# A change to a kernel

A Trainium2 kernel in Tile. Each change is traced through the code before it is run; then its result is given, and at the end why.

## The reference

~~~python
import numpy as np
import jax
import jax.numpy as jnp
def _softmax(x, axis=-1):
    return jax.nn.softmax(x, axis=axis)
def _gelu(x):
    return jax.nn.gelu(x, approximate=True)
def _silu(x):
    return jax.nn.silu(x)
def _sigmoid(x):
    return jax.nn.sigmoid(x)
def _layernorm(x, axis=-1, eps=1e-05):
    m = jnp.mean(x, axis=axis, keepdims=True)
    v = jnp.var(x, axis=axis, keepdims=True)
    return (x - m) / jnp.sqrt(v + eps)
def _scatter_add(tgt, idx, src, axis=0):
    return tgt.at[idx].add(src)
def _segment_sum(src, seg, n):
    return jax.ops.segment_sum(src, seg, n)
kernel_name = 'mk_cond_resid_d2_seqx_r2_4a87ed'
def setup_inputs(seed: int=0):
    np.random.seed(seed)
    _w = jnp.asarray
    def _rec_inputs():
        import jax
        import jax.numpy as jnp
        _rk = jax.random.key(seed)
        x = -0.000125 + 0.9999 * jax.random.normal(jax.random.fold_in(_rk, 1), (4, 1024, 512), jnp.float32)
        _lenS = 1024 - jax.random.randint(jax.random.fold_in(_rk, 7), (4,), 0, max(1, 1024 // 4) + 1, jnp.int32)
        _lenS2 = 1024 - jax.random.randint(jax.random.fold_in(_rk, 8), (4,), 0, max(1, 1024 // 4) + 1, jnp.int32)
        cond_1024 = 0.00513981 + 1.0024 * jax.random.normal(jax.random.fold_in(_rk, 11), (4, 512), jnp.float32)
        return (x, cond_1024)
    x, cond_1024 = _rec_inputs()
    def _L0_cond_setup():
        import jax, jax.numpy as jnp
        import numpy as np
        IN_FEATURES = 512
        OUT_FEATURES = 512
        BATCH = 32
        SEQ = 512
        EPS = 1e-08
        key = jax.random.key(seed)
        k1, k2, k3 = jax.random.split(key, 3)
        Efou = jax.random.normal(k1, (BATCH, SEQ, IN_FEATURES), dtype=jnp.float32)
        y = jax.random.normal(k2, (BATCH, IN_FEATURES), dtype=jnp.float32)
        weight = jax.random.normal(k3, (IN_FEATURES, OUT_FEATURES), dtype=jnp.float32)
        return {'Efou': Efou, 'y': y, 'weight': weight}
    _L0_cond_all = _L0_cond_setup()
    _L0_cond_in = {k: v for k, v in _L0_cond_all.items() if k in ('weight',)}
    del _L0_cond_all
    def _L1_cond_setup():
        import jax, jax.numpy as jnp
        import numpy as np
        D, HS, HE, E, K = (512, 1024, 512, 8, 2)
        B, T = (4, 512)
        N_SHARED = 1
        key = jax.random.key(seed)
        ks = jax.random.split(key, 9)
        g = lambda k, shape, s: jax.random.normal(k, shape, jnp.float32) * s
        return {'x': g(ks[0], (B, T, D), 1.0), 't_emb': g(ks[1], (B, D), 1.0), 'router_W': g(ks[2], (2 * D, E), 0.01), 'router_bias': jnp.zeros((E,), jnp.float32), 'w1': g(ks[3], (D, HS), 0.02), 'w3': g(ks[4], (D, HS), 0.02), 'w2': g(ks[5], (HS, D), 0.02), 'W1e': g(ks[6], (E, D, HE), 0.02), 'W2e': g(ks[7], (E, HE, D), 0.02)}
    _L1_cond_all = _L1_cond_setup()
    _L1_cond_in = {k: v for k, v in _L1_cond_all.items() if k in ('router_W', 'router_bias', 'w1', 'w3', 'w2', 'W1e', 'W2e')}
    del _L1_cond_all
    return {'x': x, 'cond_1024': cond_1024, 'L0_cond_weight': _L0_cond_in['weight'], 'L1_cond_router_W': _L1_cond_in['router_W'], 'L1_cond_router_bias': _L1_cond_in['router_bias'], 'L1_cond_w1': _L1_cond_in['w1'], 'L1_cond_w3': _L1_cond_in['w3'], 'L1_cond_w2': _L1_cond_in['w2'], 'L1_cond_W1e': _L1_cond_in['W1e'], 'L1_cond_W2e': _L1_cond_in['W2e']}
def reference(x, cond_1024, L0_cond_weight, L1_cond_router_W, L1_cond_router_bias, L1_cond_w1, L1_cond_w3, L1_cond_w2, L1_cond_W1e, L1_cond_W2e):
    import jax
    import jax.numpy as jnp
    def _L0_cond_ref(Efou, y, weight):
        import jax, jax.numpy as jnp
        import numpy as np
        IN_FEATURES = 512
        OUT_FEATURES = 512
        BATCH = 32
        SEQ = 512
        EPS = 1e-08
        scale = 1.0 / np.sqrt(np.float32(weight.shape[0]))
        ys = y * scale
        d = jax.lax.rsqrt(jnp.einsum('bi,io->bo', ys * ys, weight * weight) + EPS)
        out = jnp.einsum('bsi,io->bso', Efou * ys[:, None, :], weight) * d[:, None, :]
        return out
    def _L1_cond_ref(x, t_emb, router_W, router_bias, w1, w3, w2, W1e, W2e):
        import jax, jax.numpy as jnp
        import numpy as np
        D, HS, HE, E, K = (512, 1024, 512, 8, 2)
        B, T = (4, 512)
        N_SHARED = 1
        Bb, Tt, C = x.shape
        xf = x.reshape(-1, C)
        tf = jnp.broadcast_to(t_emb[:, None, :], (Bb, Tt, C)).reshape(-1, C)
        N = xf.shape[0]
        shared = jax.nn.silu(xf @ w1) * (xf @ w3) @ w2
        s = jax.nn.sigmoid((jnp.concatenate([xf, tf], axis=-1) @ router_W).astype(jnp.float32))
        sel_scores = s + router_bias
        _, topk_idx = jax.lax.top_k(sel_scores, K)
        s_sel = jnp.take_along_axis(s, topk_idx, axis=1)
        denom = s_sel.sum(axis=1, keepdims=True)
        gates = jnp.where(denom > 1e-09, s_sel / (denom + 1e-09), 1.0 / K).astype(x.dtype)
        combine = jnp.zeros((N, E), x.dtype).at[jnp.arange(N)[:, None], topk_idx].add(gates)
        h = jax.nn.gelu(jnp.einsum('nc,ech->enh', xf, W1e), approximate=False)
        y = jnp.einsum('enh,ehc->enc', h, W2e)
        routed = jnp.einsum('ne,enc->nc', combine, y)
        return ((shared + routed) / (N_SHARED + K)).reshape(Bb, Tt, C)
    x = x + _L0_cond_ref(x, cond_1024, L0_cond_weight)
    x = x + _L1_cond_ref(x, cond_1024, L1_cond_router_W, L1_cond_router_bias, L1_cond_w1, L1_cond_w3, L1_cond_w2, L1_cond_W1e, L1_cond_W2e)
    return x
_drawn_inputs = setup_inputs
def setup_inputs(seed=0):
    import zlib
    import numpy as np
    out = dict(_drawn_inputs(seed))
    spreads = {'L1_cond_router_bias': (0.0, 0.769)}
    factors = {'L1_cond_router_W': 19.985}
    for name, (base, spread) in spreads.items():
        noise = np.random.default_rng([zlib.crc32(name.encode()), seed]).standard_normal(out[name].shape)
        drawn = base * np.exp(spread * noise) if base else spread * noise
        out[name] = jnp.asarray(drawn.astype(out[name].dtype))
    for name, factor in factors.items():
        out[name] = (out[name] * factor).astype(out[name].dtype)
    return out
~~~

## The kernel

This version passes the check below.

~~~python
import math
from contextlib import ExitStack
import concourse.bass as bass
import concourse.tile as tile
from concourse import mybir
from concourse._compat import with_exitstack
from concourse.bass import ds, ts
from concourse.masks import make_identity
FP = mybir.dt.float32
AF = mybir.ActivationFunctionType
ALU = mybir.AluOpType
AX = mybir.AxisListType
P = 128
TB = 512
EPS = 1e-8
DENOM_MIN = 1e-9
LOWEST = -3.0e38
@with_exitstack
def kernel_body(
    ctx: ExitStack,
    tc: tile.TileContext,
    x: bass.AP,
    cond: bass.AP,
    w0: bass.AP,
    router_w: bass.AP,
    router_bias: bass.AP,
    w1: bass.AP,
    w3: bass.AP,
    w2: bass.AP,
    w1e: bass.AP,
    w2e: bass.AP,
    out: bass.AP,
):
    nc = tc.nc
    B, S, D = x.shape
    HS = w1.shape[1]
    E, _, HE = w1e.shape
    KC = D // P
    NB = B * S // TB
    NS = TB // P
    BPB = S // TB
    NHALF = HS // HE
    HC = HE // P
    scale = 1.0 / math.sqrt(D)
    third = 1.0 / 3.0
    x_r = x.rearrange("b (c s p) d -> (b c) p s d", s=NS, p=P)
    out_r = out.rearrange("b (c s p) d -> (b c) p s d", s=NS, p=P)
    const = ctx.enter_context(tc.tile_pool(name="const", bufs=1))
    resid = ctx.enter_context(tc.tile_pool(name="resid", bufs=1))
    wpool = ctx.enter_context(tc.tile_pool(name="wpool", bufs=2))
    hpool = ctx.enter_context(tc.tile_pool(name="hpool", bufs=2))
    tmp = ctx.enter_context(tc.tile_pool(name="tmp", bufs=2))
    ps_a = ctx.enter_context(tc.tile_pool(name="ps_a", bufs=4, space=bass.MemoryType.PSUM))
    ps_b = ctx.enter_context(tc.tile_pool(name="ps_b", bufs=4, space=bass.MemoryType.PSUM))
    def bank_a(name):
        return ps_a.tile([P, TB], FP, tag="a", name=name)
    def bank_b(name):
        return ps_b.tile([P, TB], FP, tag="b", name=name)
    cond_sb = const.tile([B, D], FP, name="cond_sb")
    nc.sync.dma_start(out=cond_sb, in_=cond)
    w0_sb = wpool.tile([P, KC, D], FP, tag="w3", name="w0_sb")
    nc.sync.dma_start(out=w0_sb, in_=w0.rearrange("(k p) o -> p k o", p=P))
    rw_sb = const.tile([P, 2 * KC, E], FP, name="rw_sb")
    nc.sync.dma_start(out=rw_sb, in_=router_w.rearrange("(k p) e -> p k e", p=P))
    bias_sb = const.tile([P, E], FP, name="bias_sb")
    nc.sync.dma_start(out=bias_sb, in_=router_bias.partition_broadcast(P))
    acc, xT = [], []
    for blk in range(NB):
        a = resid.tile([P, NS, D], FP, tag=f"acc{blk}", name=f"acc{blk}")
        nc.gpsimd.dma_start(out=a, in_=x_r[blk])
        acc.append(a)
        xT.append(resid.tile([P, KC, TB], FP, tag=f"xT{blk}", name=f"xT{blk}"))
    def load_unit(u):
        wa = wpool.tile([P, KC, HE], FP, tag="wa", name=f"wa{u}")
        wb = wpool.tile([P, HC, D], FP, tag="wb", name=f"wb{u}")
        wg = None
        if u < NHALF:
            wg = wpool.tile([P, KC, HE], FP, tag="w3", name=f"wg{u}")
            cols = ts(u, HE)
            first, second = w1[:, cols], w2[cols, :]
            nc.sync.dma_start(out=wg, in_=w3[:, cols].rearrange("(k p) h -> p k h", p=P))
        else:
            first, second = w1e[u - NHALF], w2e[u - NHALF]
        nc.sync.dma_start(out=wa, in_=first.rearrange("(k p) h -> p k h", p=P))
        nc.sync.dma_start(out=wb, in_=second.rearrange("(k p) d -> p k d", p=P))
        return wa, wg, wb
    ident = const.tile([P, P], FP, name="ident")
    make_identity(nc, ident)
    falling = const.tile([P, NB * NS, E], FP, name="falling")
    for e in range(E):
        nc.gpsimd.memset(falling[:, :, e : e + 1], float(E - e))
    condT = const.tile([P, KC, B], FP, name="condT")
    ysT = const.tile([P, KC, B], FP, name="ysT")
    ys2 = const.tile([P, KC, B], FP, name="ys2")
    pc = bank_b("pc")
    for k in range(KC):
        nc.tensor.transpose(pc[:, ds(k * B, B)], cond_sb[:, ts(k, P)], ident[:B, :B])
    nc.vector.tensor_copy(condT, pc[:, : KC * B].rearrange("p (k b) -> p k b", b=B))
    nc.vector.tensor_scalar(ysT, condT, scale, None, ALU.mult)
    nc.vector.tensor_tensor(ys2, ysT, ysT, ALU.mult)
    w0sq = hpool.tile([P, KC, D], FP, tag="h", name="w0sq")
    nc.vector.tensor_tensor(w0sq, w0_sb, w0_sb, ALU.mult)
    pd = bank_b("pd")
    for oc in range(KC):
        for k in range(KC):
            nc.tensor.matmul(
                pd[:, ds(oc * B, B)],
                lhsT=w0sq[:, k, ts(oc, P)],
                rhs=ys2[:, k, :],
                start=(k == 0),
                stop=(k == KC - 1),
            )
    var = const.tile([P, KC * B], FP, name="var")
    dmod = const.tile([P, KC * B], FP, name="dmod")
    newt = const.tile([P, KC * B], FP, name="newt")
    nc.vector.tensor_scalar(var, pd[:, : KC * B], EPS, None, ALU.add)
    nc.scalar.activation(newt, var, AF.Sqrt)
    nc.vector.reciprocal(dmod, newt)
    nc.vector.tensor_tensor(newt, dmod, dmod, ALU.mult)
    nc.vector.tensor_tensor(newt, newt, var, ALU.mult)
    nc.vector.tensor_scalar(newt, newt, -0.5, 1.5, ALU.mult, ALU.add)
    nc.vector.tensor_tensor(dmod, dmod, newt, ALU.mult)
    condB = hpool.tile([P, KC, B, P], FP, tag="h", name="condB")
    for k in range(KC):
        nc.vector.tensor_copy(condB[:, k], condT[:, k, :].unsqueeze(2).to_broadcast([P, B, P]))
    pt = bank_b("pt")
    for b in range(B):
        for k in range(KC):
            nc.tensor.matmul(
                pt[:, ds(b * E, E)],
                lhsT=condB[:, k, b, :],
                rhs=rw_sb[:, KC + k, :],
                start=(k == 0),
                stop=(k == KC - 1),
            )
    t_logit = const.tile([P, B, E], FP, name="t_logit")
    nc.vector.tensor_copy(t_logit, pt[:, : B * E].rearrange("p (b e) -> p b e", e=E))
    score = const.tile([P, NB * NS, E], FP, name="score")
    def modulated(b):
        wm = hpool.tile([P, KC, D], FP, tag="h", name=f"wm{b}")
        for k in range(KC):
            nc.vector.tensor_scalar(wm[:, k, :], w0_sb[:, k, :], ysT[:, k, b : b + 1], None, ALU.mult)
        return wm
    def x_transpose(blk):
        for k in range(KC):
            pb = bank_b(f"pxt{blk}_{k}")
            for s in range(NS):
                nc.tensor.transpose(pb[:, ts(s, P)], acc[blk][:, s, ts(k, P)], ident)
            nc.scalar.copy(xT[blk][:, k, :], pb)
    def linear(blk, wm):
        b = blk // BPB
        pas = []
        for oc in range(KC):
            pa = bank_a(f"pl{blk}_{oc}")
            for k in range(KC):
                nc.tensor.matmul(
                    pa,
                    lhsT=wm[:, k, ts(oc, P)],
                    rhs=xT[blk][:, k, :],
                    start=(k == 0),
                    stop=(k == KC - 1),
                )
            pas.append(pa)
        for oc in range(KC):
            nc.vector.scalar_tensor_tensor(
                xT[blk][:, oc, :],
                pas[oc],
                dmod[:, ds(oc * B + b, 1)],
                xT[blk][:, oc, :],
                ALU.mult,
                ALU.add,
            )
    def route_and_turn(blk):
        b = blk // BPB
        pr = bank_b(f"pr{blk}")
        for s in range(NS):
            for k in range(KC):
                nc.tensor.matmul(
                    pr[:, ds(s * E, E)],
                    lhsT=xT[blk][:, k, ts(s, P)],
                    rhs=rw_sb[:, k, :],
                    start=(k == 0),
                    stop=(k == KC - 1),
                )
        logit = tmp.tile([P, NS, E], FP, tag="logit", name=f"logit{blk}")
        nc.vector.tensor_tensor(
            logit,
            pr[:, : NS * E].rearrange("p (s e) -> p s e", e=E),
            t_logit[:, b : b + 1, :].to_broadcast([P, NS, E]),
            ALU.add,
        )
        nc.scalar.activation(score[:, ts(blk, NS), :], logit, AF.Sigmoid)
        for s in range(NS):
            pb = bank_b(f"px1{blk}_{s}")
            for k in range(KC):
                nc.tensor.transpose(pb[:, ts(k, P)], xT[blk][:, k, ts(s, P)], ident)
            nc.scalar.copy(acc[blk][:, s, :], pb)
    units = [load_unit(0)]
    wm = modulated(0)
    x_transpose(0)
    for blk in range(NB):
        linear(blk, wm)
        if blk + 1 < NB:
            x_transpose(blk + 1)
            if (blk + 1) % BPB == 0:
                wm = modulated((blk + 1) // BPB)
        route_and_turn(blk)
    NT = NB * NS
    sel = const.tile([P, NT, E], FP, name="sel")
    hit = const.tile([P, NT, E], FP, name="hit")
    one = const.tile([P, NT, E], FP, name="one")
    two = const.tile([P, NT, E], FP, name="two")
    gate = const.tile([P, NT, E], FP, name="gate")
    top = const.tile([P, NT], FP, name="top")
    den = const.tile([P, NT], FP, name="den")
    live = const.tile([P, NT], FP, name="live")
    def wide(v):
        return v.unsqueeze(2).to_broadcast([P, NT, E])
    def pick(onehot):
        nc.vector.tensor_reduce(top, sel, AX.X, ALU.max)
        nc.vector.tensor_tensor(hit, sel, wide(top), ALU.is_equal)
        nc.vector.tensor_tensor(hit, hit, falling, ALU.mult)
        nc.vector.tensor_reduce(top, hit, AX.X, ALU.max)
        nc.vector.tensor_tensor(onehot, falling, wide(top), ALU.is_equal)
    def gates():
        nc.vector.tensor_tensor(
            sel, score, bias_sb.unsqueeze(1).to_broadcast([P, NT, E]), ALU.add
        )
        pick(one)
        nc.vector.scalar_tensor_tensor(sel, one, LOWEST, sel, ALU.mult, ALU.add)
        pick(two)
        nc.vector.tensor_tensor(one, one, two, ALU.add)
        nc.vector.tensor_tensor(two, one, score, ALU.mult)
        nc.vector.tensor_reduce(den, two, AX.X, ALU.add)
        nc.vector.tensor_scalar(live, den, DENOM_MIN, None, ALU.is_gt)
        nc.vector.tensor_scalar(den, den, DENOM_MIN, None, ALU.add)
        nc.vector.reciprocal(top, den)
        nc.vector.tensor_tensor(top, top, live, ALU.mult)
        nc.vector.tensor_scalar(live, live, -0.5, 0.5, ALU.mult, ALU.add)
        nc.vector.tensor_tensor(gate, two, wide(top), ALU.mult)
        nc.vector.tensor_tensor(one, one, wide(live), ALU.mult)
        nc.vector.tensor_tensor(gate, gate, one, ALU.add)
        nc.vector.tensor_scalar(gate, gate, third, None, ALU.mult)
    def first_products(w, blk, name):
        ps = bank_a(name)
        for k in range(KC):
            nc.tensor.matmul(
                ps, lhsT=w[0][:, k, ts(w[1], P)], rhs=xT[blk][:, k, :], start=(k == 0), stop=(k == KC - 1)
            )
        return ps
    def stage1(u, blk):
        wa, wg, _ = units[u]
        h = hpool.tile([P, HC, TB], FP, tag="h", name=f"h{u}_{blk}")
        for hc in range(HC):
            p1 = first_products((wa, hc), blk, f"p1_{u}_{blk}_{hc}")
            if wg is None:
                nc.scalar.activation(h[:, hc, :], p1, AF.Gelu)
            else:
                p3 = first_products((wg, hc), blk, f"p3_{u}_{blk}_{hc}")
                act = tmp.tile([P, TB], FP, tag="act", name=f"act{u}_{blk}_{hc}")
                nc.scalar.activation(act, p1, AF.Silu)
                nc.vector.tensor_tensor(h[:, hc, :], act, p3, ALU.mult)
        return h
    def stage2(u, blk, h):
        wb = units[u][2]
        for s in range(NS):
            py = bank_b(f"py_{u}_{blk}_{s}")
            for hc in range(HC):
                nc.tensor.matmul(
                    py, lhsT=h[:, hc, ts(s, P)], rhs=wb[:, hc, :], start=(hc == 0), stop=(hc == HC - 1)
                )
            t = blk * NS + s
            weight = third if u < NHALF else gate[:, t, u - NHALF : u - NHALF + 1]
            nc.vector.scalar_tensor_tensor(
                acc[blk][:, s, :], py, weight, acc[blk][:, s, :], ALU.mult, ALU.add
            )
            if u == NHALF + E - 1:
                nc.sync.dma_start(out=out_r[blk][:, s, :], in_=acc[blk][:, s, :])
    jobs = [(u, blk) for u in range(NHALF + E) for blk in range(NB)]
    h = stage1(*jobs[0])
    gates()
    for i, (u, blk) in enumerate(jobs):
        if blk == 0 and u + 1 < NHALF + E:
            units.append(load_unit(u + 1))
        ahead = stage1(*jobs[i + 1]) if i + 1 < len(jobs) else None
        stage2(u, blk, h)
        h = ahead
_INS = [
    "x",
    "cond_1024",
    "L0_cond_weight",
    "L1_cond_router_W",
    "L1_cond_router_bias",
    "L1_cond_w1",
    "L1_cond_w3",
    "L1_cond_w2",
    "L1_cond_W1e",
    "L1_cond_W2e",
]
_OUTS = [((4, 1024, 512), "float32")]
def kernel(**inputs):
    import numpy as _np
    import concourse.bacc as _bacc
    import concourse.tile as _tile
    from concourse import mybir as _mybir
    from concourse.bass_utils import run_bass_kernel_spmd as _run
    nc = _bacc.Bacc("TRN2", target_bir_lowering=False, num_devices=1)
    arrays, args = {}, []
    for name in _INS:
        a = _np.ascontiguousarray(inputs[name])
        arrays[f"in_{name}_dram"] = a
        args.append(nc.dram_tensor(f"in_{name}_dram", a.shape, _mybir.dt.from_np(a.dtype), kind="ExternalInput").ap())
    for i, (shape, dtype) in enumerate(_OUTS):
        dt = _mybir.dt.from_np(_np.dtype(dtype))
        args.append(nc.dram_tensor(f"out_{i}_dram", shape, dt, kind="ExternalOutput").ap())
    with _tile.TileContext(nc) as tc:
        kernel_body(tc, *args)
    r = _run(nc, [arrays], core_ids=[0])
    got = tuple(r.results[0][f"out_{i}_dram"] for i in range(len(_OUTS)))
    return got[0]
~~~

## The check

Each version is built for the chip and then run in the instruction-level simulator with its race detector on. The run must end, and the outputs must be finite and agree with the reference within bounds. A version can fail by a data race, a semaphore race, a deadlock, NaN or inf, wrong values, a read of memory that it has not written, or a refusal by the build. The simulator fills memory that was never written with NaN and refuses most reads of bytes that still belong to an earlier tile. Tile gives a tile its slot at its first write; tiles of one tag take their slots in the order in which the code first writes them, while other ready work may be reordered; a deadlock over slots is found when the kernel is built.

## Change 1, to the kernel above

~~~diff
--- before.py
+++ after.py
@@ -5,16 +5,20 @@
 from concourse import mybir
 from concourse._compat import with_exitstack
 from concourse.bass import ds, ts
-from concourse.masks import make_identity
 FP = mybir.dt.float32
+I32 = mybir.dt.int32
+U32 = mybir.dt.uint32
 AF = mybir.ActivationFunctionType
 ALU = mybir.AluOpType
 AX = mybir.AxisListType
 P = 128
+Q = 32
 TB = 512
+GS = 256
 EPS = 1e-8
 DENOM_MIN = 1e-9
 LOWEST = -3.0e38
+TAIL = 2
 @with_exitstack
 def kernel_body(
     ctx: ExitStack,
@@ -35,256 +39,480 @@
     B, S, D = x.shape
     HS = w1.shape[1]
     E, _, HE = w1e.shape
+    N = B * S
     KC = D // P
-    NB = B * S // TB
+    NB = N // TB
     NS = TB // P
+    NT = N // P
     BPB = S // TB
-    NHALF = HS // HE
+    HSC = HS // P
     HC = HE // P
+    SUB = GS // P
+    NSLOT = 2 * N // GS + E - 1
+    ROWS = NSLOT * GS
     scale = 1.0 / math.sqrt(D)
     third = 1.0 / 3.0
-    x_r = x.rearrange("b (c s p) d -> (b c) p s d", s=NS, p=P)
-    out_r = out.rearrange("b (c s p) d -> (b c) p s d", s=NS, p=P)
+    x_f = x.rearrange("b s d -> (b s) d")
+    out_f = out.rearrange("b s d -> (b s) d")
     const = ctx.enter_context(tc.tile_pool(name="const", bufs=1))
-    resid = ctx.enter_context(tc.tile_pool(name="resid", bufs=1))
-    wpool = ctx.enter_context(tc.tile_pool(name="wpool", bufs=2))
-    hpool = ctx.enter_context(tc.tile_pool(name="hpool", bufs=2))
-    tmp = ctx.enter_context(tc.tile_pool(name="tmp", bufs=2))
+    big = ctx.enter_context(tc.tile_pool(name="big", bufs=NB))
+    shw = ctx.enter_context(tc.tile_pool(name="shw", bufs=1))
+    dram = ctx.enter_context(tc.tile_pool(name="dram", bufs=1, space=bass.MemoryType.DRAM))
     ps_a = ctx.enter_context(tc.tile_pool(name="ps_a", bufs=4, space=bass.MemoryType.PSUM))
     ps_b = ctx.enter_context(tc.tile_pool(name="ps_b", bufs=4, space=bass.MemoryType.PSUM))
     def bank_a(name):
         return ps_a.tile([P, TB], FP, tag="a", name=name)
     def bank_b(name):
         return ps_b.tile([P, TB], FP, tag="b", name=name)
-    cond_sb = const.tile([B, D], FP, name="cond_sb")
-    nc.sync.dma_start(out=cond_sb, in_=cond)
-    w0_sb = wpool.tile([P, KC, D], FP, tag="w3", name="w0_sb")
-    nc.sync.dma_start(out=w0_sb, in_=w0.rearrange("(k p) o -> p k o", p=P))
-    rw_sb = const.tile([P, 2 * KC, E], FP, name="rw_sb")
-    nc.sync.dma_start(out=rw_sb, in_=router_w.rearrange("(k p) e -> p k e", p=P))
-    bias_sb = const.tile([P, E], FP, name="bias_sb")
-    nc.sync.dma_start(out=bias_sb, in_=router_bias.partition_broadcast(P))
-    acc, xT = [], []
-    for blk in range(NB):
-        a = resid.tile([P, NS, D], FP, tag=f"acc{blk}", name=f"acc{blk}")
-        nc.gpsimd.dma_start(out=a, in_=x_r[blk])
-        acc.append(a)
-        xT.append(resid.tile([P, KC, TB], FP, tag=f"xT{blk}", name=f"xT{blk}"))
-    def load_unit(u):
-        wa = wpool.tile([P, KC, HE], FP, tag="wa", name=f"wa{u}")
-        wb = wpool.tile([P, HC, D], FP, tag="wb", name=f"wb{u}")
-        wg = None
-        if u < NHALF:
-            wg = wpool.tile([P, KC, HE], FP, tag="w3", name=f"wg{u}")
-            cols = ts(u, HE)
-            first, second = w1[:, cols], w2[cols, :]
-            nc.sync.dma_start(out=wg, in_=w3[:, cols].rearrange("(k p) h -> p k h", p=P))
-        else:
-            first, second = w1e[u - NHALF], w2e[u - NHALF]
-        nc.sync.dma_start(out=wa, in_=first.rearrange("(k p) h -> p k h", p=P))
-        nc.sync.dma_start(out=wb, in_=second.rearrange("(k p) d -> p k d", p=P))
-        return wa, wg, wb
-    ident = const.tile([P, P], FP, name="ident")
-    make_identity(nc, ident)
-    falling = const.tile([P, NB * NS, E], FP, name="falling")
+    x1_d = dram.tile([N, D], FP, name="x1_d")
+    xs_d = dram.tile([ROWS, D], FP, name="xs_d")
+    ys_d = dram.tile([ROWS, D], FP, name="ys_d")
+    base_d = dram.tile([N, D], FP, name="base_d")
+    def rows_to_features(eng, tile_ap, dram_2d):
+        v = dram_2d.rearrange("(g k j) o -> g j k o", g=KC, k=KC, j=Q)
+        for g in range(KC):
+            eng.dma_start(out=tile_ap[ts(g, Q)], in_=v[g])
+    def load_segments(eng, tile_ap, dram_rows, n):
+        v = dram_rows.rearrange("(q i) (g c) -> g i q c", i=Q, c=P)
+        for g in range(KC):
+            eng.dma_start(out=tile_ap[ts(g, Q), :n], in_=v[g])
+    def store_segments(eng, dram_rows, tile_ap):
+        v = dram_rows.rearrange("(q i) (g c) -> g i q c", i=Q, c=P)
+        for g in range(KC):
+            eng.dma_start(out=v[g], in_=tile_ap[ts(g, Q)])
+    zero = const.tile([P, D], FP, name="zero")
+    nc.gpsimd.memset(zero, 0.0)
+    falling = const.tile([P, NT, E], FP, name="falling")
     for e in range(E):
         nc.gpsimd.memset(falling[:, :, e : e + 1], float(E - e))
-    condT = const.tile([P, KC, B], FP, name="condT")
-    ysT = const.tile([P, KC, B], FP, name="ysT")
-    ys2 = const.tile([P, KC, B], FP, name="ys2")
-    pc = bank_b("pc")
-    for k in range(KC):
-        nc.tensor.transpose(pc[:, ds(k * B, B)], cond_sb[:, ts(k, P)], ident[:B, :B])
-    nc.vector.tensor_copy(condT, pc[:, : KC * B].rearrange("p (k b) -> p k b", b=B))
-    nc.vector.tensor_scalar(ysT, condT, scale, None, ALU.mult)
-    nc.vector.tensor_tensor(ys2, ysT, ysT, ALU.mult)
-    w0sq = hpool.tile([P, KC, D], FP, tag="h", name="w0sq")
-    nc.vector.tensor_tensor(w0sq, w0_sb, w0_sb, ALU.mult)
-    pd = bank_b("pd")
-    for oc in range(KC):
+    before = const.tile([P, P], FP, name="before")
+    nc.gpsimd.memset(before, 0.0)
+    nc.gpsimd.affine_select(
+        out=before, in_=before, compare_op=ALU.is_ge, fill=1.0, base=0, pattern=[[-1, P]], channel_multiplier=1
+    )
+    ones = const.tile([P, 2 * P], FP, name="ones")
+    nc.gpsimd.memset(ones, 1.0)
+    ident4 = const.tile([B, B], FP, name="ident4")
+    nc.gpsimd.memset(ident4, 0.0)
+    nc.gpsimd.affine_select(
+        out=ident4, in_=ident4, compare_op=ALU.not_equal, fill=1.0, base=0, pattern=[[-1, B]], channel_multiplier=1
+    )
+    steps = const.tile([P, NSLOT], FP, name="steps")
+    nc.gpsimd.iota(
+        steps, pattern=[[1, NSLOT]], base=0, channel_multiplier=0, allow_small_or_imprecise_dtypes=True
+    )
+    idx = [const.tile([P, NT], I32, name=f"idx{i}") for i in range(2)]
+    gate = [const.tile([P, NT], FP, name=f"gate{i}") for i in range(2)]
+    owner = const.tile([1, NSLOT], I32, name="owner")
+    rw_sb = const.tile([P, 2, KC, E], FP, name="rw_sb")
+    bias_sb = const.tile([P, E], FP, name="bias_sb")
+    score = const.tile([P, NT, E], FP, name="score")
+    dmod = const.tile([P, KC * B], FP, name="dmod")
+    t_logit = const.tile([P, B, E], FP, name="t_logit")
+    xT = [big.tile([P, KC, TB], FP, tag="big", name=f"xT{blk}") for blk in range(NB)]
+    with tc.tile_pool(name="lin", bufs=2) as lin, tc.tile_pool(name="lin1", bufs=1) as lin1:
+        cond_sb = lin1.tile([B, KC, P], FP, name="cond_sb")
+        cond_v = cond.rearrange("b (g k j) -> b k g j", g=KC, k=KC)
         for k in range(KC):
-            nc.tensor.matmul(
-                pd[:, ds(oc * B, B)],
-                lhsT=w0sq[:, k, ts(oc, P)],
-                rhs=ys2[:, k, :],
-                start=(k == 0),
-                stop=(k == KC - 1),
+            nc.sync.dma_start(out=cond_sb[:, k].rearrange("b (g j) -> b g j", g=KC), in_=cond_v[:, k])
+        w0_sb = lin1.tile([P, KC, D], FP, name="w0_sb")
+        rows_to_features(nc.sync, w0_sb, w0)
+        segs = {}
+        def load_x(blk):
+            seg = lin.tile([P, TB // Q, P], FP, tag="seg", name=f"seg{blk}")
+            load_segments(nc.sync, seg, x_f[ts(blk, TB)], TB // Q)
+            segs[blk] = seg
+        load_x(0)
+        for r in range(2):
+            rows_to_features(nc.sync, rw_sb[:, r], router_w[ts(r, D)])
+        nc.sync.dma_start(out=bias_sb, in_=router_bias.partition_broadcast(P))
+        load_x(1)
+        condT = lin1.tile([P, KC, B], FP, name="condT")
+        ysT = lin1.tile([P, KC, B], FP, name="ysT")
+        ys2 = lin1.tile([P, KC, B], FP, name="ys2")
+        pc = bank_b("pc")
+        for k in range(KC):
+            nc.tensor.transpose(pc[:, ds(k * B, B)], cond_sb[:, k], ident4)
+        nc.vector.tensor_copy(condT, pc[:, : KC * B].rearrange("p (k b) -> p k b", b=B))
+        nc.vector.tensor_scalar(ysT, condT, scale, None, ALU.mult)
+        nc.vector.tensor_tensor(ys2, ysT, ysT, ALU.mult)
+        def by_chunk(ap):
+            return ap.rearrange("p (g k j) -> p k g j", g=KC, k=KC)
+        def modulated(b):
+            wm = lin.tile([P, KC, KC, P], FP, tag="wm", name=f"wm{b}")
+            for k in range(KC):
+                nc.vector.tensor_scalar(
+                    wm[:, k].rearrange("p k (g j) -> p k g j", g=KC),
+                    by_chunk(w0_sb[:, k, :]),
+                    ysT[:, k, b : b + 1],
+                    None,
+                    ALU.mult,
+                )
+            return wm
+        def x_transpose(blk):
+            for k in range(KC):
+                nc.vector.transpose(xT[blk][:, k, :], segs[blk][:, :, ts(k, Q)])
+        wm = modulated(0)
+        x_transpose(0)
+        w0sq = lin1.tile([P, KC, KC, P], FP, name="w0sq")
+        for k in range(KC):
+            nc.scalar.activation(
+                w0sq[:, k].rearrange("p k (g j) -> p k g j", g=KC), by_chunk(w0_sb[:, k, :]), AF.Square
             )
-    var = const.tile([P, KC * B], FP, name="var")
-    dmod = const.tile([P, KC * B], FP, name="dmod")
-    newt = const.tile([P, KC * B], FP, name="newt")
-    nc.vector.tensor_scalar(var, pd[:, : KC * B], EPS, None, ALU.add)
-    nc.scalar.activation(newt, var, AF.Sqrt)
-    nc.vector.reciprocal(dmod, newt)
-    nc.vector.tensor_tensor(newt, dmod, dmod, ALU.mult)
-    nc.vector.tensor_tensor(newt, newt, var, ALU.mult)
-    nc.vector.tensor_scalar(newt, newt, -0.5, 1.5, ALU.mult, ALU.add)
-    nc.vector.tensor_tensor(dmod, dmod, newt, ALU.mult)
-    condB = hpool.tile([P, KC, B, P], FP, tag="h", name="condB")
-    for k in range(KC):
-        nc.vector.tensor_copy(condB[:, k], condT[:, k, :].unsqueeze(2).to_broadcast([P, B, P]))
-    pt = bank_b("pt")
-    for b in range(B):
-        for k in range(KC):
-            nc.tensor.matmul(
-                pt[:, ds(b * E, E)],
-                lhsT=condB[:, k, b, :],
-                rhs=rw_sb[:, KC + k, :],
-                start=(k == 0),
-                stop=(k == KC - 1),
+        pd = bank_b("pd")
+        var = lin1.tile([P, KC * B], FP, name="var")
+        newt = lin1.tile([P, KC * B], FP, name="newt")
+        def norm():
+            for oc in range(KC):
+                for k in range(KC):
+                    nc.tensor.matmul(
+                        pd[:, ds(oc * B, B)],
+                        lhsT=w0sq[:, k, oc, :],
+                        rhs=ys2[:, k, :],
+                        start=(k == 0),
+                        stop=(k == KC - 1),
+                    )
+            nc.vector.tensor_scalar(var, pd[:, : KC * B], EPS, None, ALU.add)
+            nc.scalar.activation(newt, var, AF.Sqrt)
+            nc.vector.reciprocal(dmod, newt)
+            nc.vector.tensor_tensor(newt, dmod, dmod, ALU.mult)
+            nc.vector.tensor_tensor(newt, newt, var, ALU.mult)
+            nc.vector.tensor_scalar(newt, newt, -0.5, 1.5, ALU.mult, ALU.add)
+            nc.vector.tensor_tensor(dmod, dmod, newt, ALU.mult)
+        def cond_logits():
+            condB = lin1.tile([P, KC, B, P], FP, name="condB")
+            for k in range(KC):
+                nc.vector.tensor_copy(condB[:, k], condT[:, k, :].unsqueeze(2).to_broadcast([P, B, P]))
+            pt = bank_b("pt")
+            for b in range(B):
+                for k in range(KC):
+                    nc.tensor.matmul(
+                        pt[:, ds(b * E, E)],
+                        lhsT=condB[:, k, b, :],
+                        rhs=rw_sb[:, 1, k, :],
+                        start=(k == 0),
+                        stop=(k == KC - 1),
+                    )
+            nc.vector.tensor_copy(t_logit, pt[:, : B * E].rearrange("p (b e) -> p b e", e=E))
+        def linear(blk, wm):
+            pas = []
+            for oc in range(KC):
+                pa = bank_a(f"pl{blk}_{oc}")
+                for k in range(KC):
+                    nc.tensor.matmul(
+                        pa, lhsT=wm[:, k, oc, :], rhs=xT[blk][:, k, :], start=(k == 0), stop=(k == KC - 1)
+                    )
+                pas.append(pa)
+            return pas
+        def residual(blk, pas):
+            b = blk // BPB
+            for oc in range(KC):
+                nc.vector.scalar_tensor_tensor(
+                    xT[blk][:, oc, :],
+                    pas[oc],
+                    dmod[:, ds(oc * B + b, 1)],
+                    xT[blk][:, oc, :],
+                    ALU.mult,
+                    ALU.add,
+                )
+        def route_and_store(blk):
+            b = blk // BPB
+            pr = bank_b(f"pr{blk}")
+            for s in range(NS):
+                for k in range(KC):
+                    nc.tensor.matmul(
+                        pr[:, ds(s * E, E)],
+                        lhsT=xT[blk][:, k, ts(s, P)],
+                        rhs=rw_sb[:, 0, k, :],
+                        start=(k == 0),
+                        stop=(k == KC - 1),
+                    )
+            logit = lin.tile([P, NS, E], FP, tag="logit", name=f"logit{blk}")
+            nc.vector.tensor_tensor(
+                logit,
+                pr[:, : NS * E].rearrange("p (s e) -> p s e", e=E),
+                t_logit[:, b : b + 1, :].to_broadcast([P, NS, E]),
+                ALU.add,
             )
-    t_logit = const.tile([P, B, E], FP, name="t_logit")
-    nc.vector.tensor_copy(t_logit, pt[:, : B * E].rearrange("p (b e) -> p b e", e=E))
-    score = const.tile([P, NB * NS, E], FP, name="score")
-    def modulated(b):
-        wm = hpool.tile([P, KC, D], FP, tag="h", name=f"wm{b}")
-        for k in range(KC):
-            nc.vector.tensor_scalar(wm[:, k, :], w0_sb[:, k, :], ysT[:, k, b : b + 1], None, ALU.mult)
-        return wm
-    def x_transpose(blk):
-        for k in range(KC):
-            pb = bank_b(f"pxt{blk}_{k}")
+            nc.scalar.activation(score[:, ts(blk, NS), :], logit, AF.Sigmoid)
+            back = lin.tile([P, TB // Q, P], FP, tag="back", name=f"back{blk}")
+            for k in range(KC):
+                nc.vector.transpose(back[:, :, ts(k, Q)], xT[blk][:, k, :])
+            store_segments(nc.sync, x1_d[ts(blk, TB)], back)
+        w1_sb = shw.tile([P, KC, HS], FP, name="w1_sb")
+        w3_sb = shw.tile([P, KC, HS], FP, name="w3_sb")
+        w2_sb = shw.tile([P, HSC, D], FP, name="w2_sb")
+        for blk in range(NB):
+            pas = linear(blk, wm)
+            if blk == 0:
+                norm()
+                cond_logits()
+            if blk + 1 < NB:
+                x_transpose(blk + 1)
+            residual(blk, pas)
+            if blk + 2 < NB:
+                load_x(blk + 2)
+            if blk + 1 < NB and (blk + 1) % BPB == 0:
+                wm = modulated((blk + 1) // BPB)
+            route_and_store(blk)
+            if blk == 0:
+                fill = xs_d[: ROWS - GS].rearrange("(n r p) d -> n p r d", p=P, r=2 * SUB)
+                rest = zero.unsqueeze(1).to_broadcast([P, 2 * SUB, D])
+                for n in range(ROWS // (2 * GS)):
+                    nc.gpsimd.dma_start(out=fill[n], in_=rest)
+                nc.gpsimd.dma_start(
+                    out=xs_d[ds(ROWS - GS, GS)].rearrange("(r p) d -> p r d", p=P), in_=rest[:, :SUB]
+                )
+            if blk == 1:
+                rows_to_features(nc.sync, w1_sb, w1)
+                rows_to_features(nc.sync, w3_sb, w3)
+                nc.sync.dma_start(out=w2_sb, in_=w2.rearrange("(k p) d -> p k d", p=P))
+    row = ctx.enter_context(tc.tile_pool(name="row", bufs=10))
+    hpool = ctx.enter_context(tc.tile_pool(name="hpool", bufs=3))
+    tmp = ctx.enter_context(tc.tile_pool(name="tmp", bufs=2))
+    def row_tile(name):
+        return row.tile([P, D], FP, tag="row", name=name)
+    def shared(blk, keep):
+        h = None
+        py = [bank_b(f"ps{blk}_{s}") for s in range(NS)]
+        def second(hc, h):
             for s in range(NS):
-                nc.tensor.transpose(pb[:, ts(s, P)], acc[blk][:, s, ts(k, P)], ident)
-            nc.scalar.copy(xT[blk][:, k, :], pb)
-    def linear(blk, wm):
-        b = blk // BPB
-        pas = []
-        for oc in range(KC):
-            pa = bank_a(f"pl{blk}_{oc}")
+                nc.tensor.matmul(
+                    py[s],
+                    lhsT=h[:, hc % 2, ts(s, P)],
+                    rhs=w2_sb[:, hc, :],
+                    start=(hc == 0),
+                    stop=(hc == HSC - 1),
+                )
+        hs = []
+        for hc in range(HSC):
+            p1 = bank_a(f"p1_{blk}_{hc}")
             for k in range(KC):
                 nc.tensor.matmul(
-                    pa,
-                    lhsT=wm[:, k, ts(oc, P)],
-                    rhs=xT[blk][:, k, :],
-                    start=(k == 0),
-                    stop=(k == KC - 1),
-                )
-            pas.append(pa)
-        for oc in range(KC):
-            nc.vector.scalar_tensor_tensor(
-                xT[blk][:, oc, :],
-                pas[oc],
-                dmod[:, ds(oc * B + b, 1)],
-                xT[blk][:, oc, :],
-                ALU.mult,
-                ALU.add,
-            )
-    def route_and_turn(blk):
-        b = blk // BPB
-        pr = bank_b(f"pr{blk}")
-        for s in range(NS):
+                    p1, lhsT=w1_sb[:, k, ts(hc, P)], rhs=xT[blk][:, k, :], start=(k == 0), stop=(k == KC - 1)
+                )
+            p3 = bank_a(f"p3_{blk}_{hc}")
             for k in range(KC):
                 nc.tensor.matmul(
-                    pr[:, ds(s * E, E)],
-                    lhsT=xT[blk][:, k, ts(s, P)],
-                    rhs=rw_sb[:, k, :],
-                    start=(k == 0),
-                    stop=(k == KC - 1),
-                )
-        logit = tmp.tile([P, NS, E], FP, tag="logit", name=f"logit{blk}")
-        nc.vector.tensor_tensor(
-            logit,
-            pr[:, : NS * E].rearrange("p (s e) -> p s e", e=E),
-            t_logit[:, b : b + 1, :].to_broadcast([P, NS, E]),
-            ALU.add,
-        )
-        nc.scalar.activation(score[:, ts(blk, NS), :], logit, AF.Sigmoid)
+                    p3, lhsT=w3_sb[:, k, ts(hc, P)], rhs=xT[blk][:, k, :], start=(k == 0), stop=(k == KC - 1)
+                )
+            if hc % 2 == 0:
+                h = hpool.tile([P, 2, TB], FP, tag="h", name=f"h{blk}_{hc}")
+            hs.append(h)
+            act = tmp.tile([P, TB], FP, tag="act", name=f"act{blk}_{hc}")
+            nc.scalar.activation(act, p1, AF.Silu)
+            nc.vector.tensor_tensor(h[:, hc % 2, :], act, p3, ALU.mult)
+            if hc > 0:
+                second(hc - 1, hs[hc - 1])
+        second(HSC - 1, hs[HSC - 1])
+        kept = []
         for s in range(NS):
-            pb = bank_b(f"px1{blk}_{s}")
-            for k in range(KC):
-                nc.tensor.transpose(pb[:, ts(k, P)], xT[blk][:, k, ts(s, P)], ident)
-            nc.scalar.copy(acc[blk][:, s, :], pb)
-    units = [load_unit(0)]
-    wm = modulated(0)
-    x_transpose(0)
-    for blk in range(NB):
-        linear(blk, wm)
-        if blk + 1 < NB:
-            x_transpose(blk + 1)
-            if (blk + 1) % BPB == 0:
-                wm = modulated((blk + 1) // BPB)
-        route_and_turn(blk)
-    NT = NB * NS
-    sel = const.tile([P, NT, E], FP, name="sel")
-    hit = const.tile([P, NT, E], FP, name="hit")
-    one = const.tile([P, NT, E], FP, name="one")
-    two = const.tile([P, NT, E], FP, name="two")
-    gate = const.tile([P, NT, E], FP, name="gate")
-    top = const.tile([P, NT], FP, name="top")
-    den = const.tile([P, NT], FP, name="den")
-    live = const.tile([P, NT], FP, name="live")
+            t = blk * NS + s
+            r = row_tile(f"base{t}")
+            nc.sync.dma_start(out=r, in_=x1_d[ts(t, P)])
+            nc.vector.scalar_tensor_tensor(r, py[s], third, r, ALU.mult, ALU.add)
+            if keep:
+                kept.append(r)
+            else:
+                nc.scalar.dma_start(out=base_d[ts(t, P)], in_=r)
+        return kept
     def wide(v):
         return v.unsqueeze(2).to_broadcast([P, NT, E])
+    route = ctx.enter_context(ExitStack())
+    rt = route.enter_context(tc.tile_pool(name="rt", bufs=1))
+    sel = rt.tile([P, NT, E], FP, name="sel")
+    hit = rt.tile([P, NT, E], FP, name="hit")
+    one = rt.tile([P, NT, E], FP, name="one")
+    two = rt.tile([P, NT, E], FP, name="two")
+    picked = rt.tile([P, E, NT], FP, name="picked")
+    run = rt.tile([P, E, NT], FP, name="run")
+    top = rt.tile([P, NT], FP, name="top")
+    den = rt.tile([P, NT], FP, name="den")
+    live = rt.tile([P, NT], FP, name="live")
+    half = rt.tile([P, NT], FP, name="half")
+    last = rt.tile([P, E + 1], FP, name="last")
+    cnt = rt.tile([P, E], FP, name="cnt")
+    shift = rt.tile([P, E], FP, name="shift")
+    ns = rt.tile([P, E], FP, name="ns")
+    upto = rt.tile([P, E], FP, name="upto")
+    full = rt.tile([P, E, N // GS], FP, name="full")
+    edge = rt.tile([P, N // GS], FP, name="edge")
+    own = rt.tile([P, NSLOT, E], FP, name="own")
+    ownf = rt.tile([P, NSLOT], FP, name="ownf")
     def pick(onehot):
         nc.vector.tensor_reduce(top, sel, AX.X, ALU.max)
         nc.vector.tensor_tensor(hit, sel, wide(top), ALU.is_equal)
         nc.vector.tensor_tensor(hit, hit, falling, ALU.mult)
         nc.vector.tensor_reduce(top, hit, AX.X, ALU.max)
         nc.vector.tensor_tensor(onehot, falling, wide(top), ALU.is_equal)
-    def gates():
+    def picks():
         nc.vector.tensor_tensor(
             sel, score, bias_sb.unsqueeze(1).to_broadcast([P, NT, E]), ALU.add
         )
         pick(one)
         nc.vector.scalar_tensor_tensor(sel, one, LOWEST, sel, ALU.mult, ALU.add)
         pick(two)
-        nc.vector.tensor_tensor(one, one, two, ALU.add)
-        nc.vector.tensor_tensor(two, one, score, ALU.mult)
-        nc.vector.tensor_reduce(den, two, AX.X, ALU.add)
+        nc.vector.tensor_tensor(picked.rearrange("p e t -> p t e"), one, two, ALU.add)
+        nc.vector.tensor_tensor_scan(
+            run.rearrange("p e t -> p (e t)"),
+            ones,
+            picked.rearrange("p e t -> p (e t)"),
+            0.0,
+            ALU.mult,
+            ALU.add,
+        )
+        nc.vector.memset(last[:, 0:1], 0.0)
+        nc.vector.tensor_copy(last[:, 1:].unsqueeze(2), run[:, :, NT - 1 : NT])
+        nc.vector.tensor_tensor(cnt, last[:, 1:], last[:, :E], ALU.subtract)
+    def positions():
+        pp = bank_b("pp")
+        nc.tensor.matmul(pp[:, :E], lhsT=before, rhs=cnt, start=True, stop=True)
+        nc.tensor.matmul(pp[:, ds(E, E)], lhsT=ones[:, :P], rhs=cnt, start=True, stop=True)
+        nc.vector.tensor_tensor(shift, pp[:, :E], last[:, :E], ALU.subtract)
+        nc.vector.tensor_scalar(edge, steps[:, : N // GS], float(GS), None, ALU.mult)
+        nc.vector.tensor_copy(cnt, pp[:, ds(E, E)])
+        nc.vector.tensor_tensor(
+            full,
+            cnt.unsqueeze(2).to_broadcast([P, E, N // GS]),
+            edge.unsqueeze(1).to_broadcast([P, E, N // GS]),
+            ALU.is_gt,
+        )
+        nc.vector.tensor_reduce(ns, full, AX.X, ALU.add)
+        nc.vector.tensor_tensor_scan(upto, ones[:, :E], ns, 0.0, ALU.mult, ALU.add)
+        nc.vector.tensor_tensor(
+            own,
+            steps.unsqueeze(2).to_broadcast([P, NSLOT, E]),
+            upto.unsqueeze(1).to_broadcast([P, NSLOT, E]),
+            ALU.is_ge,
+        )
+        nc.vector.tensor_reduce(ownf, own, AX.X, ALU.add)
+        nc.vector.tensor_scalar(owner, ownf[0:1, :], float(E - 1), None, ALU.min)
+        nc.vector.tensor_tensor(upto, upto, ns, ALU.subtract)
+        nc.vector.scalar_tensor_tensor(shift, upto, float(GS), shift, ALU.mult, ALU.add)
+        nc.vector.tensor_tensor(run, run, picked, ALU.subtract)
+        nc.vector.tensor_tensor(run, run, shift.unsqueeze(2).to_broadcast([P, E, NT]), ALU.add)
+        for onehot, i in ((one, 0), (two, 1)):
+            nc.vector.tensor_tensor(hit, onehot, run.rearrange("p e t -> p t e"), ALU.mult)
+            nc.vector.tensor_reduce(top, hit, AX.X, ALU.add)
+            nc.vector.tensor_copy(idx[i], top)
+    def gates():
+        for onehot, g in ((one, gate[0]), (two, gate[1])):
+            nc.vector.tensor_tensor(hit, onehot, score, ALU.mult)
+            nc.vector.tensor_reduce(g, hit, AX.X, ALU.add)
+        nc.vector.tensor_tensor(den, gate[0], gate[1], ALU.add)
         nc.vector.tensor_scalar(live, den, DENOM_MIN, None, ALU.is_gt)
         nc.vector.tensor_scalar(den, den, DENOM_MIN, None, ALU.add)
         nc.vector.reciprocal(top, den)
         nc.vector.tensor_tensor(top, top, live, ALU.mult)
-        nc.vector.tensor_scalar(live, live, -0.5, 0.5, ALU.mult, ALU.add)
-        nc.vector.tensor_tensor(gate, two, wide(top), ALU.mult)
-        nc.vector.tensor_tensor(one, one, wide(live), ALU.mult)
-        nc.vector.tensor_tensor(gate, gate, one, ALU.add)
-        nc.vector.tensor_scalar(gate, gate, third, None, ALU.mult)
-    def first_products(w, blk, name):
-        ps = bank_a(name)
+        nc.vector.tensor_scalar(half, live, -0.5, 0.5, ALU.mult, ALU.add)
+        for g in gate:
+            nc.vector.tensor_tensor(g, g, top, ALU.mult)
+            nc.vector.tensor_tensor(g, g, half, ALU.add)
+            nc.vector.tensor_scalar(g, g, third, None, ALU.mult)
+    scatters = []
+    def scatter(t):
+        r = row_tile(f"xr{t}")
+        nc.sync.dma_start(out=r, in_=x1_d[ts(t, P)])
+        for i in range(2):
+            ins = nc.gpsimd.indirect_dma_start(
+                out=xs_d,
+                out_offset=bass.IndirectOffsetOnAxis(ap=idx[i][:, t : t + 1].bitcast(U32), axis=0),
+                in_=r,
+                in_offset=None,
+                bounds_check=ROWS - 1,
+            )
+            for other in scatters:
+                tc.declare_no_dep(ins.ins, other.ins, reason="positions are distinct")
+            scatters.append(ins)
+    xg_pool = {}
+    def fetch(j):
+        ev = nc.values_load(
+            owner[0:1, j : j + 1], engines=[mybir.EngineType.SP], min_val=0, max_val=E - 1
+        )
+        wa = big.tile([P, KC, HE], FP, tag="big", name=f"wa{j}")
+        wb = big.tile([P, HC, D], FP, tag="big", name=f"wb{j}")
+        va = w1e.rearrange("e (g k j) h -> e g j k h", g=KC, k=KC, j=Q)
+        for g in range(KC):
+            nc.sync.dma_start(out=wa[ts(g, Q)], in_=va[ds(ev, 1), g][0])
+        nc.sync.dma_start(
+            out=wb, in_=w2e.rearrange("e (k p) d -> e p k d", p=P)[ds(ev, 1)][0]
+        )
+        seg = slot.tile([P, GS // Q, P], FP, tag="xseg", name=f"xseg{j}")
+        load_segments(nc.sync, seg, xs_d[ts(j, GS)], GS // Q)
+        xg = slot.tile([P, KC, GS], FP, tag="xg", name=f"xg{j}")
         for k in range(KC):
-            nc.tensor.matmul(
-                ps, lhsT=w[0][:, k, ts(w[1], P)], rhs=xT[blk][:, k, :], start=(k == 0), stop=(k == KC - 1)
-            )
-        return ps
-    def stage1(u, blk):
-        wa, wg, _ = units[u]
-        h = hpool.tile([P, HC, TB], FP, tag="h", name=f"h{u}_{blk}")
-        for hc in range(HC):
-            p1 = first_products((wa, hc), blk, f"p1_{u}_{blk}_{hc}")
-            if wg is None:
-                nc.scalar.activation(h[:, hc, :], p1, AF.Gelu)
-            else:
-                p3 = first_products((wg, hc), blk, f"p3_{u}_{blk}_{hc}")
-                act = tmp.tile([P, TB], FP, tag="act", name=f"act{u}_{blk}_{hc}")
-                nc.scalar.activation(act, p1, AF.Silu)
-                nc.vector.tensor_tensor(h[:, hc, :], act, p3, ALU.mult)
+            nc.vector.transpose(xg[:, k, :], seg[:, :, ts(k, Q)])
+        return wa, wb, xg
+    def stage1(j, w):
+        wa, _, xg = w
+        h = hpool.tile([P, HC, GS], FP, tag="h", name=f"hs{j}")
+        per = TB // GS
+        for hp in range(HC // per):
+            ph = ps_a.tile([P, per, GS], FP, tag="a", name=f"ph{j}_{hp}")
+            for i in range(per):
+                for k in range(KC):
+                    nc.tensor.matmul(
+                        ph[:, i],
+                        lhsT=wa[:, k, ts(hp * per + i, P)],
+                        rhs=xg[:, k, :],
+                        start=(k == 0),
+                        stop=(k == KC - 1),
+                    )
+            nc.scalar.activation(h[:, ts(hp, per), :], ph, AF.Gelu)
         return h
-    def stage2(u, blk, h):
-        wb = units[u][2]
-        for s in range(NS):
-            py = bank_b(f"py_{u}_{blk}_{s}")
+    def stage2(j, w, h):
+        wb = w[1]
+        for s in range(SUB):
+            py = bank_b(f"py{j}_{s}")
             for hc in range(HC):
                 nc.tensor.matmul(
                     py, lhsT=h[:, hc, ts(s, P)], rhs=wb[:, hc, :], start=(hc == 0), stop=(hc == HC - 1)
                 )
-            t = blk * NS + s
-            weight = third if u < NHALF else gate[:, t, u - NHALF : u - NHALF + 1]
-            nc.vector.scalar_tensor_tensor(
-                acc[blk][:, s, :], py, weight, acc[blk][:, s, :], ALU.mult, ALU.add
+            r = row_tile(f"yr{j}_{s}")
+            nc.vector.tensor_copy(r, py)
+            nc.scalar.dma_start(out=ys_d[ds(j * GS + s * P, P)], in_=r)
+    def combine(t, r):
+        if r is None:
+            r = row_tile(f"acc{t}")
+            nc.sync.dma_start(out=r, in_=base_d[ts(t, P)])
+        for i in range(2):
+            y = row_tile(f"y{t}_{i}")
+            nc.gpsimd.indirect_dma_start(
+                out=y,
+                out_offset=None,
+                in_=ys_d,
+                in_offset=bass.IndirectOffsetOnAxis(ap=idx[i][:, t : t + 1].bitcast(U32), axis=0),
+                bounds_check=ROWS - 1,
             )
-            if u == NHALF + E - 1:
-                nc.sync.dma_start(out=out_r[blk][:, s, :], in_=acc[blk][:, s, :])
-    jobs = [(u, blk) for u in range(NHALF + E) for blk in range(NB)]
-    h = stage1(*jobs[0])
+            nc.vector.scalar_tensor_tensor(r, y, gate[i][:, t : t + 1], r, ALU.mult, ALU.add)
+        nc.sync.dma_start(out=out_f[ts(t, P)], in_=r)
+    early = NB - TAIL
+    picks()
+    shared(0, False)
+    positions()
     gates()
-    for i, (u, blk) in enumerate(jobs):
-        if blk == 0 and u + 1 < NHALF + E:
-            units.append(load_unit(u + 1))
-        ahead = stage1(*jobs[i + 1]) if i + 1 < len(jobs) else None
-        stage2(u, blk, h)
-        h = ahead
+    for t in range(NT):
+        scatter(t)
+    route.close()
+    slot = ctx.enter_context(tc.tile_pool(name="slot", bufs=2))
+    for blk in range(1, early):
+        shared(blk, False)
+    w = fetch(0)
+    h = stage1(0, w)
+    for j in range(NSLOT):
+        if j + 1 < NSLOT:
+            w_next = fetch(j + 1)
+            h_next = stage1(j + 1, w_next)
+        stage2(j, w, h)
+        if j + 1 < NSLOT:
+            w, h = w_next, h_next
+    for blk in range(early, NB):
+        kept = shared(blk, True)
+        for t in range((blk - early) * NT // TAIL, (blk - early + 1) * NT // TAIL):
+            if t < early * NS:
+                combine(t, None)
+        for s, r in enumerate(kept):
+            combine(blk * NS + s, r)
 _INS = [
     "x",
     "cond_1024",
~~~

### Trace

1. The diff, in order.
 - Constants: `Q = 32`, `GS = 256`, `TAIL = 2`. `make_identity` goes.
 - Pools: `resid` and `wpool` become `big` (8 slots, tag "big") and `shw`. DRAM tiles `x1_d`, `xs_d`, `ys_d` and `base_d` appear. The PSUM pools keep 4+4 banks.
 - Constants built on GpSimd: `zero`, `before`, `ones`, `ident4`, `steps`.
 - Linear stage: PE transposes become `nc.vector.transpose` on `seg` tiles, with permuted features. `x1` goes to DRAM.
 - Routing: positions, `idx`, `gate`, `owner`, then scatters into `xs_d`.
 - Experts: 39 slots with a runtime expert index. `combine` gathers from `ys_d`.

2. Numbers: N=4096, NT=32, NB=8, NSLOT = 32+7 = 39, ROWS = 9984. Worst padding is the sum of ceil(c_e/256) with the counts summing to 8192. That is at most 32+7 whole slots, since 8 remainders cannot raise the total by 8. So 39 slots suffice.

3. Space per partition.
 - In the linear phase: const about 7 KiB, big 64, shw 48, lin 48.25 (seg, wm and back at 2×8 KiB each, plus logit), lin1 about 26.3. That makes about 194 KiB, under the 208 that the Trainium skill's SBUF page gives.
 - Later: 119 + row 20 + hpool 12 + tmp 4 + rt 9 or slot 16, about 171. It fits.

4. Is the feature order consistent? `load_segments` puts x[q·32+i, g·128+c] at partition g·32+i, place (q,c). Transposing columns `ts(k, Q)` in 32×32 blocks gives partition g·32+j, column q·32+i, feature g·128+k·32+j. `rows_to_features` uses "(g k j) o -> g j k o", the same partition and chunk. `cond_v` follows it as well. `by_chunk` permutes the output columns of `wm` and `w0sq`, so `pl` and `dmod` come out in that order, and the in-place residual matches. The `back` transpose reverses it exactly. The VectorE page says the engine transposes 32×32 blocks only, which is what this layout uses. The operands are [128,512] against [128,16,32], equal in elements; whether the builder demands equal shapes is not printed.

5. New GpSimd operands. The compute operands are all SBUF: `before` keeps 0 where p−i ≥ 0 and fills 1 for p<i, so the matmul sums earlier partitions. `ident4` fills 1 on the diagonal. `steps` covers 39 values. No GpSimd operand lies in PSUM.

6. First writes in the linear loop. `load_x(0)` and `load_x(1)` fill two seg slots. At blk=0, `x_transpose(1)` has read seg1, then `load_x(2)` takes seg0's slot, already read. At blk=6 `x_transpose(7)` reads seg7, loaded at blk=5. `norm()` precedes `residual(0)`, so `dmod` is written first, and `cond_logits()` precedes `route_and_store(0)`. `wm` changes at blk=1, 3, 5 after that block's linear was issued; two slots hold both.

7. PSUM. `pd`, `pt`, `pr` and `ph` hold several start/stop groups in one bank, but each finishes before the next starts; `start` clears bits and not data, by the PSUM page. The two `pp` groups are single matmuls on disjoint columns. `shared` holds four b banks for `py` across the whole hc loop while p1/p3 rotate in a. Nothing inside that loop writes a fifth b tile, and the interleaved groups sit in separate banks. Vector operations read at most one PSUM input: `act` with `p3`, `pp` with `last`.

8. Zero fill. 9728 rows split as n=19, r=4, p=128; `ROWS // (2 * GS)` is 19. The last 256 rows take `rest[:, :SUB]`. All 9984 rows are written, so the padding rows that a slot reads are finite.

9. Positions. `run` is an inclusive scan over (e t), 256 elements, and `ones` has 256. `last[:, e]` is the total before expert e. The position is run − picked + prefix − last + 256·(first slot). Taking expert 0, partition 0, first token: 0−0+0 = 0. `full` counts m·256 < cnt, which is ceil: cnt=256 gives 1, cnt=257 gives 2. `own` counts experts with upto ≤ j; unused slots give 8, clamped to 7. `owner` and `idx` are exact integers. `cnt` is rewritten only after both matmuls read it, an order that Tile keeps.

10. Gates. `one` and `two` are no longer overwritten, since the sum goes to `picked`. Dead rows get 0.5 through `half`, and each gate is scaled by a third. The base is x1 + shared/3. This matches the reference.

11. Are unordered scatters a race? `tc.declare_no_dep` removes the order between scatters, all naming `xs_d`. The rows from step 9 are distinct for every (token, choice) pair, so no byte is written twice. Fill to scatter, and scatter to the slot reads, are not declared free. How the tracker keeps 64 unordered writers for a later reader, and whether the detector uses true rows, is not printed. `rt` closes afterwards, but scatters read only `idx`, which is in const.

12. Slots under tag "big". `shared(0)`..`shared(5)` free six slots; xT6 and xT7 stay for the tail. Three weight pairs are 6 slots: fetch(0), fetch(1), fetch(2). Can wa3 stick behind xT6? Slots come from a free pool, so wa3 takes wa0's slot after `stage1(0)`. At j=37, fetch(38) likewise meets older pairs already consumed. The `h` tiles alive are two of three, xseg and xg two each. No cycle appears.

13. Tag "row", 10 slots. In the tail `shared(6, True)` keeps 4 rows, and each `combine` needs at most 3 more, all free once its output DMA has finished. For blk=6, t runs 0..15 and then rows 24..27; for blk=7, t runs 16..23 and then 28..31. Every token is output once. Kept rows are written before the combine tiles, so 4+3 ≤ 10 always advances.

14. Slot data. `va[ds(ev, 1), g][0]` gives [32,4,512], equal to `wa[ts(g, Q)]`; `wb` is natural and so are the columns of `wa`. `xg` is in the same permuted order as `wa`. `ev` stays in 0..7. All 39 slots write 256 rows of `ys_d` from the Activation queue, and the gathers from GpSimd come later in code on the tracked DRAM tile. `base_d` is written for t<24 and read only there.

15. Weighing: no certain fault was found. The layout algebra, counts, space and slot cycles close. The riskiest new access is the unordered set of scatters into `xs_d`; the exclusive positions built with `nc.vector.tensor_tensor(run, run, picked, ALU.subtract)` and `shift` keep their rows apart. What is left is the detector's or tracker's view of them, and acceptance of the reshaped vector transposes. The forecast is a pass.

Verdict before the run: it passes the check (chance of passing: 75 in 100).

### Result

The version passed the check. It also gave the right result on a Trainium2 chip.

## Why change 1 passed

A near version produced NaN or inf:

~~~text
NonfiniteError: xs_d_73 has 21504 nan elements, 65.625%
~~~

From that version to this one:

~~~diff
--- before.py
+++ after.py
@@ -81,4 +81,6 @@
         for g in range(KC):
             eng.dma_start(out=v[g], in_=tile_ap[ts(g, Q)])
+    zero = const.tile([P, D], FP, name="zero")
+    nc.gpsimd.memset(zero, 0.0)
     falling = const.tile([P, NT, E], FP, name="falling")
     for e in range(E):
@@ -254,4 +256,12 @@
                 wm = modulated((blk + 1) // BPB)
             route_and_store(blk)
+            if blk == 0:
+                fill = xs_d[: ROWS - GS].rearrange("(n r p) d -> n p r d", p=P, r=2 * SUB)
+                rest = zero.unsqueeze(1).to_broadcast([P, 2 * SUB, D])
+                for n in range(ROWS // (2 * GS)):
+                    nc.gpsimd.dma_start(out=fill[n], in_=rest)
+                nc.gpsimd.dma_start(
+                    out=xs_d[ds(ROWS - GS, GS)].rearrange("(r p) d -> p r d", p=P), in_=rest[:, :SUB]
+                )
             if blk == 1:
                 rows_to_features(nc.sync, w1_sb, w1)
~~~

The weakest place is the padding in `xs_d`. The scatters write 2·4096 = 8192 rows, yet the 39 slots of 256 rows make 9984, and `load_segments(nc.sync, seg, xs_d[ts(j, GS)], GS // Q)` reads every row of every slot. Under the check's rule that unwritten memory holds NaN, the 1792 other rows must be written first.

The fill does that. `fill` takes 9728 rows as 19 pieces of 4·128, `ROWS // (2 * GS)` is 19, and the last DMA writes the remaining 256 rows from `zero`. It stands in the code before the scatters, and no `declare_no_dep` names it, since only scatters enter `scatters`; Tile therefore keeps the order.

The near version lacks both `zero` and the fill. Its message fits one load: 21504 / 0.65625 = 32768 elements, which is 256 rows by 128 columns of one `g`. At 128 columns, 21504 is 168 rows, so that slot likely held 88 scattered rows and 168 unwritten ones. The message names `xs_d_73`, not the DMA.

Padding rows stay in their own token columns and rows, and `combine` gathers only at `idx`. The near version's garbage would thus likely not reach the output on a chip (not run).

The trace in hindsight. The forecast was right. Step 8 decided it: 19·512 + 256 = 9984 rows filled, so slots read finite padding. Steps 2 and 9 supply the 39 slots and the distinct rows. No step fails in its conclusion, but step 11's clause that the scatters read only `idx` is too narrow: each also reads its source tile `r`, from the `row` pool, which outlives `rt` as well. The pass settles two doubts for this version: step 4's unequal shapes in `nc.vector.transpose` were accepted, and step 11's 64 undeclared-order scatters raised no race. Both had rested on unprinted builder or detector behaviour. The trace named no fault.

To carry over. When dense work is replaced by scattering tokens into fixed-size slots, compare the rows the scatter writes with the rows the slot loads read, and check that an earlier write, kept ordered before the scatter, covers at least the difference.
